# A change to a kernel

A Trainium2 kernel in raw Bass. Each change is traced through the code before it is run; then its result is given, and at the end why.

## The inputs

From the reference program:

~~~python
kernel_name = 'mk_adaln_attn_ffn_d1_seqx_r8_93ae92'
~~~

The reference program's inputs, by name, type and shape:

~~~text
x: float32 [128, 32, 128]
itok_B_0_2: int32 [128]
itok_B_0_63: int32 [128]
L0_cond_W1: float32 [128, 32]
L0_cond_b1: float32 [32]
L0_cond_v: float32 [32]
L0_attn_W_kv_down: float32 [128, 128]
L0_attn_W_k_up: float32 [128, 128]
L0_attn_W_v_up: float32 [128, 128]
L0_attn_W_q: float32 [128, 128]
L0_attn_W_q_rope: float32 [128, 32]
L0_attn_W_k_rope: float32 [128, 32]
L0_attn_W_o: float32 [128, 128]
L0_cond2_W: float32 [64, 128, 128]
L0_cond2_b: float32 [64, 128]
L0_ffn_gate_w: float32 [64, 128]
L0_ffn_gate_bias: float32 [64]
L0_ffn_We_gate: float32 [64, 128, 64]
L0_ffn_We_up: float32 [64, 128, 64]
L0_ffn_We_down: float32 [64, 64, 128]
L0_ffn_Ws_gate: float32 [128, 64]
L0_ffn_Ws_up: float32 [128, 64]
L0_ffn_Ws_down: float32 [64, 128]
~~~

## The kernel

This version passes the check below. Parts that the changes do not touch are left out, as marked.

~~~python
import numpy as np
import concourse.bass as bass
from concourse import mybir
from concourse.alu_op_type import AluOpType as ALU
from contextlib import ExitStack
F32 = mybir.dt.float32
F32R = mybir.dt.float32r
I32 = mybir.dt.int32
ACT = mybir.ActivationFunctionType
AX = mybir.AxisListType.X
P = 128
D = 128
SEQ = 32
NSEQ = 128
HEADS, HD = 16, 8
ROPE = 32
TOK = 512
NBLK = NSEQ * SEQ // TOK
TILES = TOK // P
SPT = P // SEQ
SPB = TOK // SEQ
CATS = 64
E, F = 64, 64
GROUPS, PER_GROUP, TOP_GROUPS, TOP_K = 8, 8, 4, 8
ROUTE_SCALE = 2.5
NPAIR = E // 2
UNITS = NPAIR + 1
ATT_SCALE = 1.0 / float(np.sqrt(HD + ROPE))
MASKED = -1.0e30
HG = 4
NG = HEADS // HG
VC = HD + 1
W_COLS, W_TOTAL = {}, 0
# ... lines 34 to 37 left out
C_COLS, C_TOTAL = {}, 0
# ... lines 39 to 44 left out
    def col(name):
        a, w = C_COLS[name]
        return c[:, a:a + w]
# ... lines 48 to 66 left out
def adaln_attention_moe(nc, x_tok, x_feat, prompt, cats, cond_w, cond_b, weights, consts, gate_bias,
                        we_gate, we_up, we_down, ws_gu, ws_down, out):
    ctx = ExitStack()
    with ctx:
        def sb(name, shape, dt=F32):
            return ctx.enter_context(nc.sbuf_tensor(name, shape, dt))
        def sem(name):
            return ctx.enter_context(nc.semaphore(name))
        w = sb("w", [P, W_TOTAL])
        c = sb("c", [P, C_TOTAL])
        W = {n: w[:, a:a + k] for n, (a, k) in W_COLS.items()}
        C = {n: c[:, a:a + k] for n, (a, k) in C_COLS.items()}
# ... lines 79 to 84 left out
        gbias = sb("gbias", [P, E])
# ... lines 86 to 89 left out
        small = sb("small", [P, 16])
        h_feat = sb("h_feat", [P, TOK])
        q_grp = sb("q_grp", [P, NG, TOK])
# ... lines 93 to 99 left out
        rope_mask = sb("rope_mask", [P, TILES, SEQ])
# ... lines 101 to 107 left out
        score = sb("score", [P, TILES, E])
        biased = sb("biased", [P, TILES, E])
        rt = sb("rt", [P, 3, TILES * E])
# ... lines 111 to 115 left out
        NCW = 4
        NH = 3
# ... lines 118 to 137 left out
        h_dram = nc.dram_tensor("pooled_scratch", [P, NSEQ * SEQ], F32).ap()
        cw_dram = nc.dram_tensor("cw_scratch", [E, NSEQ * SEQ], F32).ap()
        def bank(name):
            return ctx.enter_context(nc.psum_tensor(name, [P, 512], F32))
        A0, A1, A2 = bank("A0"), bank("A1"), bank("A2")
        G = [bank("G0"), bank("G1")]
        U = [bank("U0"), bank("U1")]
        Y = bank("Y")
        S = {}
        for name in """consts_in xf_in0 xf_in1 xt_in0 xt_in1 stage_in0 stage_in1 stage_in2 stage_in3
                small_in split_hi split_lo setup fold_ps folded cat_ps hidden_ps tanh_done score_ps pool_sub pool_exp
                pool_prob pooled_ps pooled_ready h_stored0 h_stored1
                h_in res_in krope_in wcat_in cw_stored y_free cwb_in0 cwb_in1 cwb_in2 cwb_in3
                q_ps rope_ps k_ps q_ready rot_ready rope_summed k_ready v_ps v_ready rope_score_ps rope_mask_ready
                score_tile_ps biased_tile sub_tile prob_tile probT_ps probT_ready av_ps att_ready attT_ps attT_ready
                wo_ps x2_ready c2tok_ps c2tok_ready c2_ps c2_ready gate_ps tanh_gate cw_ready cwT_ps cwT_ready
                dve_chain c_hi_ready c_lo_ready x2_moved gate_done silu_done up_done weighted hid_ready hi_ready
                lo_ready down_done y_ready sum_free""".split():
            S[name] = sem(name)
        stage_in = [S[f"stage_in{i}"] for i in range(4)]
        cwb_in = [S[f"cwb_in{i}"] for i in range(4)]
        def wait(eng, name, value):
            if not (isinstance(value, int) and value <= 0):
                eng.wait_ge(S[name], value)
        HALF = NBLK // 2
        CONSTS = 6 * 16
        NSPLIT = 24
        EARLY = 13
        CHAIN_SETUP = 13
        CHAIN_POOL = 10
        CHAIN_BASE = CHAIN_SETUP + CHAIN_POOL
        CHAIN = 30
        block = ctx.enter_context(nc.Block())
        @block.sync
        def _(sp):
# ... lines 173 to 176 left out
            def stage_load(i):
                if i >= 4:
                    sp.wait_ge(S["split_lo"], i - 3)
                if i < NSPLIT:
                    src = (we_gate, we_up, we_down)[i // 8][:, bass.ts(i % 8, TOK)]
                    sp.dma_start(stage[:, i % 4, :], src).then_inc(stage_in[i % 4], 16)
                else:
                    sp.dma_start(stage[:, 0, 0:2 * F], ws_gu).then_inc(stage_in[0], 16)
                    sp.dma_start(stage[0:F, 0, 2 * F:2 * F + D], ws_down).then_inc(S["small_in"], 16)
            def attention_loads(p, blk):
                if p == 0:
                    wait(sp, "wo_ps", blk)
                    sp.dma_start(h_feat[:, :], h_dram[:, bass.ds(blk * TOK, TOK)]).then_inc(S["h_in"], 16)
                    wait(sp, "x2_ready", blk)
                    sp.dma_start(xf[:, :], x_feat[:, bass.ds(blk * TOK, TOK)]).then_inc(S["res_in"], 16)
                elif p == 4:
                    sp.wait_ge(S["rope_summed"], blk + 1)
                    sp.dma_start(k_rope[:, :], rope_sum[ROPE:2 * ROPE, :]).then_inc(S["krope_in"], 16)
                elif 12 <= p < 20:
                    for s in range(2 * (p - 12), 2 * (p - 12) + 2):
                        cat = sp.value_load(cat_row[0:1, bass.ds(blk * SPB + s, 1)], min_val=0, max_val=CATS - 1)
                        if s == 0:
                            sp.wait_ge(S["score_tile_ps"], blk * TILES + TILES)
                        sp.dma_start(wcat[:, s, :], cond_w[bass.ds(cat * D, D), :]).then_inc(S["wcat_in"], 16)
                elif p == 32:
                    sp.wait_ge(S["cwT_ready"], blk + 1)
                    dst = cw_dram[:, bass.ds(blk * TOK, TOK)].rearrange("e (u two n) -> e u two n", two=2, n=P)
                    for i in range(2):
                        sp.dma_start(dst[:, :, i, :], cw_feat[E * i:E * i + E, :].rearrange("e (u n) -> e u n", n=P))\
                            .then_inc(S["cw_stored"], 16)
# ... lines 207 to 214 left out
                        .then_inc(S[f"xt_in{j}"], 16)
            for i in range(4, EARLY + 4):
                stage_load(i)
            for i in range(2):
                sp.wait_ge(S[f"h_stored{i}"], 16 * HALF)
            for p in range(UNITS):
                attention_loads(p, 0)
                if EARLY + 4 + p <= NSPLIT:
                    stage_load(EARLY + 4 + p)
            def experts_loads(b, following):
                for p in range(UNITS):
                    if following is not None:
                        attention_loads(p, following)
                    if p < NPAIR:
                        sp.wait_ge(S["weighted"], (b + 1) * NPAIR + max(0, p - NCW + 1))
                        if p == 0:
                            sp.wait_ge(S["cw_stored"], (b + 1) * 32)
                        src = cw_dram[2 * p:2 * p + 2, bass.ds(b * TOK, TOK)].unsqueeze(1).to_broadcast([2, F, TOK])
                        sp.dma_start(cwb[:, p % NCW, :], src).then_inc(cwb_in[p % NCW], 16)
# ... lines 234 to 238 left out
        @block.scalar
        def _(act):
            def attention_step(p, blk):
                if p < 4:
                    if p == 0:
                        act.wait_ge(S["q_ps"], blk + 1)
                    nc.scalar.mul(q_grp[:, p, :], A2[:, :], C["group"][:, p:p + 1]).then_inc(S["q_ready"], 1)
                elif p < 8:
                    s = p - 4
                    if s == 0:
                        act.wait_ge(S["v_ps"], blk + 1)
                    for r in range(HG):
                        src = A0[32 * s:32 * s + 32, :].rearrange("p (t c r d) -> p t c r d", t=TILES, c=NG, r=HG)
                        dst = v_blk[32 * r:32 * r + 32, :, s, :, r * VC:r * VC + HD]
                        last = nc.scalar.copy(dst, src[:, :, :, r, :])
                    last.then_inc(S["v_ready"], 1)
                elif p == 10:
                    for t in range(TILES):
                        act.wait_ge(S["sub_tile"], blk * TILES + t + 1)
                        nc.scalar.activation(s_t[:, t, :], s_t[:, t, :], ACT.Exp, scale=ATT_SCALE)\
                            .then_inc(S["prob_tile"], 1)
                elif 11 <= p < 15:
                    t = p - 11
                    act.wait_ge(S["probT_ps"], blk * TILES + t + 1)
                    if t >= 2:
                        act.wait_ge(S["av_ps"], blk * TILES + t - 1)
                    nc.scalar.copy(pt_sb[:, t % 2, :], A1[:, :]).then_inc(S["probT_ready"], 1)
                elif p == 16:
                    act.wait_ge(S["attT_ps"], blk + 1)
                    nc.scalar.copy(att_feat[:, :], A1[:, :]).then_inc(S["attT_ready"], 1)
                elif p == 18:
                    act.wait_ge(S["c2tok_ps"], blk + 1)
                    nc.scalar.copy(c2_tok, A1[:, :]).then_inc(S["c2tok_ready"], 1)
                elif p == 20:
                    act.wait_ge(S["gate_ps"], blk + 1)
                    nc.scalar.activation(score[:, :, :].rearrange("p t e -> p (t e)"), A2[:, 0:TILES * E], ACT.Tanh,
                                         scale=0.5).then_inc(S["tanh_gate"], 1)
                elif p == 28:
                    act.wait_ge(S["cwT_ps"], blk + 1)
                    wait(act, "cw_stored", blk * 32)
                    nc.scalar.copy(cw_feat[:, :], A0[:, 0:TOK // 2]).then_inc(S["cwT_ready"], 1)
            def switch(blk):
                wait(act, "gate_done", blk * UNITS)
                act.wait_ge(S["c2_ready"], blk + 1)
                nc.scalar.copy(c_hi[:, :], c2[:, :]).then_inc(S["c_hi_ready"], 1)
            def split(i):
                act.wait_ge(stage_in[i % 4], 16 * (i // 4 + 1))
                if i < NSPLIT:
                    hi = (wg_hi, wu_hi, wd_hi)[i // 8]
                    nc.scalar.copy(hi[:, 4 * (i % 8):4 * (i % 8) + 4, :].rearrange("p a b -> p (a b)"),
                                   stage[:, i % 4, :]).then_inc(S["split_hi"], 1)
                else:
                    act.wait_ge(S["small_in"], 16)
                    nc.scalar.copy(wg_hi[:, NPAIR, :], stage[:, 0, 0:2 * F])
                    nc.scalar.copy(wd_hi[0:F, NPAIR, :], stage[0:F, 0, 2 * F:2 * F + D]).then_inc(S["split_hi"], 1)
# ... lines 294 to 316 left out
            for i in range(NBLK):
                split(next(splits))
                act.wait_ge(S["pooled_ps"], i + 1)
                if i >= 2:
                    act.wait_ge(S[f"h_stored{i % 2}"], 16 * (i // 2))
                nc.scalar.copy(pooled[:, i % 2, :], (A0, A1)[i % 2][:, :]).then_inc(S["pooled_ready"], 1)
                act.wait_ge(S["pooled_ready"], i + 1)
                act.dma_start(h_dram[:, bass.ts(i, TOK)], pooled[:, i % 2, :]).then_inc(S[f"h_stored{i % 2}"], 16)
# ... lines 325 to 360 left out
        def _(pool):
            def attention_step(p, blk):
                if p == 1:
                    pool.wait_ge(S["rot_ready"], blk + 1)
                    nc.gpsimd.tensor_add(rope_sum[:, :], rot[:, 0, :], rot[:, 1, :]).then_inc(S["rope_summed"], 1)
                elif 6 <= p < 10:
                    t = p - 6
                    pool.wait_ge(S["biased_tile"], blk * TILES + t + 1)
                    s = s_t[:, t, :].rearrange("p (h k) -> p h k", k=SEQ)
                    nc.gpsimd.tensor_sub(s, s, head_max[:, t, :].unsqueeze(2).to_broadcast([P, HEADS, SEQ]))\
                        .then_inc(S["sub_tile"], 1)
            def split(i):
                pool.wait_ge(S["split_hi"], i + 1)
                if i < NSPLIT:
                    hi, lo = ((wg_hi, wg_lo), (wu_hi, wu_lo), (wd_hi, wd_lo))[i // 8]
                    hi, lo = (a[:, 4 * (i % 8):4 * (i % 8) + 4, :].rearrange("p a b -> p (a b)") for a in (hi, lo))
                    nc.gpsimd.tensor_sub(lo, stage[:, i % 4, :], hi.bitcast(F32)).then_inc(S["split_lo"], 1)
                else:
                    nc.gpsimd.tensor_sub(wg_lo[:, NPAIR, :], stage[:, 0, 0:2 * F], wg_hi[:, NPAIR, :].bitcast(F32))
                    nc.gpsimd.tensor_sub(wd_lo[0:F, NPAIR, :], stage[0:F, 0, 2 * F:2 * F + D],
                                         wd_hi[0:F, NPAIR, :].bitcast(F32)).then_inc(S["split_lo"], 1)
            pool.memset(pool_pt[:, :, :, :, :], 0.0)
            nc.gpsimd.memset(v_blk[:, :, :, :, :], 0.0).then_inc(S["setup"], 1)
            pool.wait_ge(S["setup"], 1)
            v_ones = v_blk[:, :, :, :, :].rearrange("p t s c m -> p (t s c) m")
            for r in range(HG):
                last = nc.gpsimd.memset(v_ones[32 * r:32 * r + 32, :, r * VC + HD:r * VC + VC], 1.0)
            last.then_inc(S["setup"], 1)
            pool.wait_ge(S["setup"], 2)
            for i in range(EARLY):
                split(i)
            for p in range(UNITS):
                attention_step(p, 0)
                if EARLY + p <= NSPLIT:
                    split(EARLY + p)
            def experts(b, following):
                for p in range(UNITS):
                    pool.wait_ge(S["hi_ready"], b * UNITS + p + 1)
                    if p >= NH:
                        pool.wait_ge(S["down_done"], b * UNITS + p - NH + 1)
                    n = P if p < NPAIR else F
                    nc.gpsimd.tensor_sub(hid_lo[0:n, p % NH, :], hid[0:n, p % NH, :],
                                         hid_hi[0:n, p % NH, :].bitcast(F32)).then_inc(S["lo_ready"], 1)
                    if following is not None:
                        attention_step(p, following)
            with pool.Fori(0, NBLK - 1) as b:
                experts(b, b + 1)
            experts(NBLK - 1, None)
        @block.vector
        def _(dve):
            steps = [0]
            def chain(ins, blk):
                steps[0] += 1
                ins.then_inc(S["dve_chain"], 1)
                dve.wait_ge(S["dve_chain"], CHAIN_BASE + blk * CHAIN + steps[0])
            def attention_step(p, blk):
                if p == 0:
                    steps[0] = 0
                    dve.wait_ge(S["rope_ps"], blk + 1)
                    for i in range(2):
                        rows = slice(2 * ROPE * i, 2 * ROPE * (i + 1))
                        last = nc.vector.tensor_mul(
                            rot[:, i, :].rearrange("p (s t) -> p s t", t=SEQ),
                            A0[rows, :].rearrange("p (s t) -> p s t", t=SEQ),
                            C["rotary"][rows].unsqueeze(1).to_broadcast([2 * ROPE, SPB, SEQ]))
                    last.then_inc(S["rot_ready"], 1)
                elif 1 <= p < 5:
                    h = p - 1
                    if h == 0:
                        dve.wait_ge(S["k_ps"], blk + 1)
                    nc.vector.tensor_scalar(k_blk[:, h, :], A1[:, :], C["head_of_group"][:, h:h + 1], None, ALU.mult)\
                        .then_inc(S["k_ready"], 1)
                    if h == 3:
                        dve.wait_ge(S["rope_score_ps"], blk + 1)
                        nc.vector.tensor_add(rope_mask[:, :, :],
                                             A2[:, 0:TILES * SEQ].rearrange("p (t k) -> p t k", k=SEQ),
                                             C["causal"].unsqueeze(1).to_broadcast([P, TILES, SEQ]))\
                            .then_inc(S["rope_mask_ready"], 1)
                elif p < 9:
                    t = p - 5
                    if t == 0:
                        dve.wait_ge(S["rope_mask_ready"], blk + 1)
                    dve.wait_ge(S["score_tile_ps"], blk * TILES + t + 1)
                    s = s_t[:, t, :].rearrange("p (h k) -> p h k", k=SEQ)
                    chain(nc.vector.tensor_add(s, (A2, A1)[t % 2][:, :].rearrange("p (h k) -> p h k", k=SEQ),
                                               rope_mask[:, t, :].unsqueeze(1).to_broadcast([P, HEADS, SEQ])), blk)
                    nc.vector.tensor_reduce(head_max[:, t, :], s, AX, ALU.max).then_inc(S["biased_tile"], 1)
                elif 12 <= p < 16:
                    t = p - 12
                    ps = (A0, A2)[t % 2][:, 0:HEADS * VC].rearrange("p (h m) -> p h m", m=VC)
                    dve.wait_ge(S["av_ps"], blk * TILES + t + 1)
                    chain(nc.vector.reciprocal(rden[:, t, :], ps[:, :, HD]), blk)
                    nc.vector.tensor_mul(att[:, t, :, :], ps[:, :, 0:HD],
                                         rden[:, t, :].unsqueeze(2).to_broadcast([P, HEADS, HD]))\
                        .then_inc(S["att_ready"], 1)
                elif p == 17:
                    wait(dve, "x2_moved", blk)
                    dve.wait_ge(S["res_in"], 16 * blk + 16)
                    dve.wait_ge(S["wo_ps"], blk + 1)
                    nc.vector.tensor_add(x2_next[:, :], A0[:, :], xf[:, :]).then_inc(S["x2_ready"], 1)
                elif p == 19:
                    dve.wait_ge(S["c2_ps"], blk + 1)
                    nc.vector.tensor_add(c2[:, :].rearrange("p (s t) -> p s t", t=SEQ),
                                         A0[:, :].rearrange("p (s t) -> p s t", t=SEQ),
                                         cat_bias[:, bass.ds(blk * SPB, SPB)].unsqueeze(2).to_broadcast([P, SPB, SEQ]))\
                        .then_inc(S["c2_ready"], 1)
                elif 21 <= p < 28:
                    (routing_scores, routing_pairs, routing_compare, routing_groups, routing_top, routing_chosen,
                     routing_weights)[p - 21](blk)
                    if p == 27:
                        assert steps[0] == CHAIN, steps[0]
            flat = biased[:, :, :].rearrange("p t (g e) -> p (t g) e", e=PER_GROUP)
            TG = TILES * GROUPS
            rest = rt[:, 0, :].rearrange("p (t e) -> p t e", e=E)
            def sorted_pair(level, which):
                width, at = PER_GROUP >> (level + 1), TG * (PER_GROUP - (PER_GROUP >> level))
                return rt[:, which, at:at + TG * width].rearrange("p (n w) -> p n w", w=width), width
            def routing_scores(blk):
                dve.wait_ge(S["tanh_gate"], blk + 1)
                chain(nc.vector.tensor_scalar(score[:, :, :], score[:, :, :], 0.5, 0.5, ALU.mult, ALU.add), blk)
                chain(nc.vector.tensor_add(biased[:, :, :], score[:, :, :],
                                           gbias[:, :].unsqueeze(1).to_broadcast([P, TILES, E])), blk)
                (large, width), (little, _) = sorted_pair(0, 0), sorted_pair(0, 1)
                nc.vector.tensor_tensor(large, flat[:, :, 0:width], flat[:, :, width:2 * width], ALU.max)
                chain(nc.vector.tensor_tensor(little, flat[:, :, 0:width], flat[:, :, width:2 * width], ALU.min), blk)
            def routing_pairs(blk):
                for level in (1, 2):
                    (large, width), (little, _) = sorted_pair(level, 0), sorted_pair(level, 1)
                    (v, _), (low, _) = sorted_pair(level - 1, 0), sorted_pair(level - 1, 1)
                    other = rt[:, 2, 0:TG * width].rearrange("p (n w) -> p n w", w=width)
                    nc.vector.tensor_tensor(large, v[:, :, 0:width], v[:, :, width:2 * width], ALU.max)
                    nc.vector.tensor_tensor(little, v[:, :, 0:width], v[:, :, width:2 * width], ALU.min)
                    chain(nc.vector.tensor_tensor(other, low[:, :, 0:width], low[:, :, width:2 * width], ALU.max), blk)
                    chain(nc.vector.tensor_tensor(little, little, other, ALU.max), blk)
            def routing_compare(blk):
                (large, _), (little, _) = sorted_pair(2, 0), sorted_pair(2, 1)
                chain(nc.vector.tensor_add(best[:, :, :].rearrange("p t g -> p (t g)"), large[:, :, 0], little[:, :, 0]),
                      blk)
                wide = [P, TILES, GROUPS, GROUPS]
                mine, others = best[:, :, :].unsqueeze(3).to_broadcast(wide), best[:, :, :].unsqueeze(2).to_broadcast(wide)
                above, ties = (rt[:, i, :].rearrange("p (t g o) -> p t g o", g=GROUPS, o=GROUPS) for i in (0, 1))
                nc.vector.tensor_tensor(above, others, mine, ALU.is_gt)
                chain(nc.vector.tensor_tensor(ties, others, mine, ALU.is_equal), blk)
            def routing_groups(blk):
                lower = C["lower"].unsqueeze(1).to_broadcast([P, TILES, GROUPS * GROUPS])
                tie_rows = rt[:, 1, :].rearrange("p (t n) -> p t n", n=GROUPS * GROUPS)
                chain(nc.vector.tensor_mul(tie_rows, tie_rows, lower), blk)
                chain(nc.vector.tensor_add(rt[:, 0, :], rt[:, 0, :], rt[:, 1, :]), blk)
                rank = rt[:, 2, 0:TG]
                chain(nc.vector.tensor_reduce(rank, rt[:, 0, :].rearrange("p (n o) -> p n o", o=GROUPS), AX, ALU.add), blk)
                chain(nc.vector.tensor_scalar(rank, rank, float(TOP_GROUPS), MASKED, ALU.is_ge, ALU.mult), blk)
                chain(nc.vector.tensor_add(flat, flat, rank.unsqueeze(2).to_broadcast([P, TG, PER_GROUP])), blk)
            def routing_top(blk):
                for t in range(TILES):
                    last = nc.vector.max(best[:, t, :], biased[:, t, :])
                chain(last, blk)
            def routing_chosen(blk):
                for t in range(TILES):
                    last = nc.vector.match_replace(rest[:, t, :], best[:, t, :], biased[:, t, :], -3.0e38)
                chain(last, blk)
                chain(nc.vector.tensor_tensor(rest, rest, biased[:, :, :], ALU.not_equal), blk)
            def routing_weights(blk):
                chain(nc.vector.tensor_mul(rest, rest, score[:, :, :]), blk)
                chain(nc.vector.tensor_reduce(small[:, 0:TILES], rest, AX, ALU.add), blk)
                chain(nc.vector.tensor_scalar_add(small[:, 0:TILES], small[:, 0:TILES], 1e-20), blk)
                chain(nc.vector.reciprocal(small[:, 4:4 + TILES], small[:, 0:TILES]), blk)
                chain(nc.vector.tensor_scalar_mul(small[:, 4:4 + TILES], small[:, 4:4 + TILES], ROUTE_SCALE), blk)
                nc.vector.tensor_mul(cw[:, :, :], rest, small[:, 4:4 + TILES].unsqueeze(2).to_broadcast([P, TILES, E]))\
                    .then_inc(S["cw_ready"], 1)
            def setup(ins):
                steps[0] += 1
                ins.then_inc(S["dve_chain"], 1)
                dve.wait_ge(S["dve_chain"], steps[0])
# ... lines 534 to 559 left out
            def half(a, j):
                return a[:, HALF * TILES * j:HALF * TILES * (j + 1)]
            def over_row(a):
                return a.unsqueeze(2).to_broadcast([P, HALF * TILES, SEQ])
# ... lines 564 to 586 left out
                    last.then_inc(S["pool_prob"], 1)
            assert steps[0] == CHAIN_BASE, steps[0]
            for p in range(UNITS):
                attention_step(p, 0)
            def switch(blk):
                dve.wait_ge(S["c_hi_ready"], blk + 1)
                nc.vector.tensor_sub(c_lo[:, :], c2[:, :], c_hi[:, :].bitcast(F32)).then_inc(S["c_lo_ready"], 1)
# ... lines 594 to 621 left out
        def _(pe):
            def mm(dst, lhsT, rhs, **k):
                k.setdefault("start", True)
                k.setdefault("stop", True)
                return nc.tensor.matmul(dst, lhsT, rhs, **k)
            def attention_step(p, blk):
                if p == 0:
                    pe.wait_ge(S["h_in"], blk * 16 + 16)
                    mm(A2[:, :], W["q"], h_feat[:, :]).then_inc(S["q_ps"], 1)
                    wait(pe, "cwT_ready", blk)
                    mm(A0[:, :], rope_w[:, :], h_feat[:, :]).then_inc(S["rope_ps"], 1)
                    mm(A1[:, :], k_w[:, :], h_feat[:, :]).then_inc(S["k_ps"], 1)
                elif p == 4:
                    pe.wait_ge(S["rot_ready"], blk + 1)
                    pe.wait_ge(S["q_ready"], blk * NG + NG)
                    pe.wait_ge(S["krope_in"], blk * 16 + 16)
# ... lines 638 to 642 left out
                        last = mm(A2[32 * r:32 * r + 32, bass.ts(t, SEQ)], rope_sum[0:ROPE, bass.ts(s, SEQ)],
                                  k_rope[:, bass.ts(s, SEQ)])
                    last.then_inc(S["rope_score_ps"], 1)
                elif 5 <= p < 9:
                    t = p - 5
                    if t == 0:
                        pe.wait_ge(S["rope_mask_ready"], blk + 1)
                        pe.wait_ge(S["k_ready"], blk * HG + HG)
# ... lines 651 to 654 left out
                            tok = bass.ts(t * SPT + r, SEQ)
                            last = mm((A2, A1)[t % 2][32 * r:32 * r + 32, bass.ts(g, P)], q_grp[:, g, tok], k_blk[:, :, tok])
                    last.then_inc(S["score_tile_ps"], 1)
                if 11 <= p < 15:
                    t = p - 11
                    pe.wait_ge(S["prob_tile"], blk * TILES + t + 1)
                    if t == 0:
                        pe.wait_ge(S["biased_tile"], blk * TILES + TILES)
                    else:
                        pe.wait_ge(S["probT_ready"], blk * TILES + t)
                    for g in range(NG):
                        last = nc.tensor.transpose(A1[:, bass.ts(g, P)], s_t[:, t, bass.ts(g, P)], C["ident"])
                    last.then_inc(S["probT_ps"], 1)
                if 12 <= p < 16:
                    t = p - 12
                    pe.wait_ge(S["probT_ready"], blk * TILES + t + 1)
                    if t == 0:
                        pe.wait_ge(S["v_ready"], blk * TILES + TILES)
# ... lines 673 to 676 left out
                            last = mm((A0, A2)[t % 2][32 * r:32 * r + 32, bass.ts(g, HG * VC)],
                                      pt_sb[:, t % 2, g * P + 32 * r:g * P + 32 * r + 32], v_blk[:, t, r, g, :])
                    last.then_inc(S["av_ps"], 1)
                elif p == 16:
                    pe.wait_ge(S["att_ready"], blk * TILES + TILES)
                    for t in range(TILES):
                        last = nc.tensor.transpose(A1[:, bass.ts(t, P)], att[:, t, :, :].rearrange("p h d -> p (h d)"),
                                                   C["ident"])
                    last.then_inc(S["attT_ps"], 1)
                elif p == 17:
                    pe.wait_ge(S["attT_ready"], blk + 1)
                    mm(A0[:, :], W["o"], att_feat[:, :]).then_inc(S["wo_ps"], 1)
                elif p == 18:
                    pe.wait_ge(S["x2_ready"], blk + 1)
                    pe.wait_ge(S["wcat_in"], blk * (16 * SPB) + 16 * SPB)
                    for s in range(SPB):
                        t, r = divmod(s, SPT)
                        last = mm(A1[32 * r:32 * r + 32, bass.ts(t, D)], x2_next[:, bass.ts(s, SEQ)], wcat[:, s, :])
                    last.then_inc(S["c2tok_ps"], 1)
                elif p == 19:
                    pe.wait_ge(S["c2tok_ready"], blk + 1)
                    for t in range(TILES):
                        last = nc.tensor.transpose(A0[:, bass.ts(t, P)], c2_tok[:, bass.ts(t, D)], C["ident"])
                    last.then_inc(S["c2_ps"], 1)
                elif p == 20:
                    pe.wait_ge(S["c2_ready"], blk + 1)
                    for t in range(TILES):
                        last = mm(A2[:, bass.ts(t, E)], c2[:, bass.ts(t, P)], W["gate"])
                    last.then_inc(S["gate_ps"], 1)
                elif p == 28:
                    pe.wait_ge(S["cw_ready"], blk + 1)
                    for t in range(0, TILES, 2):
                        last = nc.tensor.transpose(A0[:, bass.ts(t // 2, P)], cw[:, t:t + 2, :].rearrange("p t e -> p (t e)"),
# ... lines 710 to 745 left out
            def three(dst, w_hi, w_lo, m_hi, m_lo, first, final):
                mm(dst, w_hi, m_hi, start=first, stop=False)
                mm(dst, w_lo, m_hi, start=False, stop=False)
                return mm(dst, w_hi, m_lo, start=False, stop=final)
# ... lines 750 to 778 left out
def kernel(x, itok_B_0_2, itok_B_0_63, L0_cond_W1, L0_cond_b1, L0_cond_v, L0_attn_W_kv_down, L0_attn_W_k_up,
# ... lines 780 to 784 left out
    def swapped(a):
        a = np.asarray(a)
        return np.concatenate([a, a[:, ROPE // 2:], a[:, :ROPE // 2]], 1)
    def experts_in(a):
        return np.ascontiguousarray(np.transpose(np.asarray(a), (1, 0, 2)).reshape(D, E * F))
    tokens = np.asarray(x).reshape(NSEQ * SEQ, D)
    arrays = {
# ... lines 792 to 797 left out
        "weights": np.concatenate([np.asarray(a) for a in (
            np.asarray(L0_attn_W_kv_down).T, L0_attn_W_q, L0_attn_W_k_up, L0_attn_W_v_up, swapped(L0_attn_W_k_rope),
            L0_attn_W_o, swapped(L0_attn_W_q_rope), L0_cond_W1, np.tile(np.asarray(L0_cond_b1), TILES)[:, None],
            np.tile(np.asarray(L0_cond_v), TILES)[:, None], np.asarray(L0_ffn_gate_w).T)], 1),
# ... lines 802 to 811 left out
    for name, a in arrays.items():
        a = np.ascontiguousarray(a)
        feeds[f"in_{name}"] = a
        args.append(nc.dram_tensor(f"in_{name}", a.shape, mybir.dt.from_np(a.dtype), kind="ExternalInput").ap())
    result = nc.dram_tensor("out_feat", (D, NSEQ * SEQ), F32, kind="ExternalOutput").ap()
# ... lines 817 to 820 left out
~~~

## The check

Each version is built for the chip and then run in the instruction-level simulator with its race detector on. The run must end, and the outputs must be finite and agree with the reference within bounds. A version can fail by a data race, a semaphore race, a deadlock, NaN or inf, wrong values, a read of memory that it has not written, or a refusal by the build. The simulator fills memory that was never written with NaN and refuses most reads of bytes that still belong to an earlier tile.

## Change 1, to the kernel above

~~~diff
--- before.py
+++ after.py
@@ -150,7 +150,7 @@
                 h_in res_in krope_in wcat_in cw_stored y_free cwb_in0 cwb_in1 cwb_in2 cwb_in3
                 q_ps rope_ps k_ps q_ready rot_ready rope_summed k_ready v_ps v_ready rope_score_ps rope_mask_ready
                 score_tile_ps biased_tile sub_tile prob_tile probT_ps probT_ready av_ps att_ready attT_ps attT_ready
-                wo_ps x2_ready c2tok_ps c2tok_ready c2_ps c2_ready gate_ps tanh_gate cw_ready cwT_ps cwT_ready
+                wo_ps x2_ready c2tok_ps c2tok_ready c2_ps c2_ready gate_ps tanh_gate score_ready biased_ready compared beaten_ready cw_ready cwT_ps cwT_ready
                 dve_chain c_hi_ready c_lo_ready x2_moved gate_done silu_done up_done weighted hid_ready hi_ready
                 lo_ready down_done y_ready sum_free""".split():
             S[name] = sem(name)
@@ -166,7 +166,8 @@
         CHAIN_SETUP = 13
         CHAIN_POOL = 10
         CHAIN_BASE = CHAIN_SETUP + CHAIN_POOL
-        CHAIN = 30
+        CHAIN = 24
+        CWT = 31
         block = ctx.enter_context(nc.Block())
         @block.sync
         def _(sp):
@@ -185,15 +186,16 @@
                     sp.dma_start(stage[0:F, 0, 2 * F:2 * F + D], ws_down).then_inc(S["small_in"], 16)
             def attention_loads(p, blk):
                 if p == 0:
-                    wait(sp, "wo_ps", blk)
-                    sp.dma_start(h_feat[:, :], h_dram[:, bass.ds(blk * TOK, TOK)]).then_inc(S["h_in"], 16)
+                    if not isinstance(blk, int):
+                        wait(sp, "wo_ps", blk)
+                        sp.dma_start(h_feat[:, :], h_dram[:, bass.ds(blk * TOK, TOK)]).then_inc(S["h_in"], 16)
                     wait(sp, "x2_ready", blk)
                     sp.dma_start(xf[:, :], x_feat[:, bass.ds(blk * TOK, TOK)]).then_inc(S["res_in"], 16)
                 elif p == 4:
                     sp.wait_ge(S["rope_summed"], blk + 1)
                     sp.dma_start(k_rope[:, :], rope_sum[ROPE:2 * ROPE, :]).then_inc(S["krope_in"], 16)
-                elif 12 <= p < 20:
-                    for s in range(2 * (p - 12), 2 * (p - 12) + 2):
+                elif 13 <= p < 21:
+                    for s in range(2 * (p - 13), 2 * (p - 13) + 2):
                         cat = sp.value_load(cat_row[0:1, bass.ds(blk * SPB + s, 1)], min_val=0, max_val=CATS - 1)
                         if s == 0:
                             sp.wait_ge(S["score_tile_ps"], blk * TILES + TILES)
@@ -215,12 +217,16 @@
                         .then_inc(S[f"xt_in{j}"], 16)
             for i in range(4, EARLY + 4):
                 stage_load(i)
-            for i in range(2):
-                sp.wait_ge(S[f"h_stored{i}"], 16 * HALF)
+            sp.wait_ge(S["hidden_ps"], 2)
+            attention_loads(0, 0)
+            attention_loads(4, 0)
             for p in range(UNITS):
-                attention_loads(p, 0)
                 if EARLY + 4 + p <= NSPLIT:
                     stage_load(EARLY + 4 + p)
+                if p > 4:
+                    attention_loads(p, 0)
+            for i in range(2):
+                sp.wait_ge(S[f"h_stored{i}"], 16 * (HALF + i - 1))
             def experts_loads(b, following):
                 for p in range(UNITS):
                     if following is not None:
@@ -239,12 +245,12 @@
         @block.scalar
         def _(act):
             def attention_step(p, blk):
-                if p < 4:
-                    if p == 0:
+                if 1 <= p < 5:
+                    if p == 1:
                         act.wait_ge(S["q_ps"], blk + 1)
-                    nc.scalar.mul(q_grp[:, p, :], A2[:, :], C["group"][:, p:p + 1]).then_inc(S["q_ready"], 1)
-                elif p < 8:
-                    s = p - 4
+                    nc.scalar.mul(q_grp[:, p - 1, :], A2[:, :], C["group"][:, p - 1:p]).then_inc(S["q_ready"], 1)
+                elif 5 <= p < 9:
+                    s = p - 5
                     if s == 0:
                         act.wait_ge(S["v_ps"], blk + 1)
                     for r in range(HG):
@@ -257,23 +263,27 @@
                         act.wait_ge(S["sub_tile"], blk * TILES + t + 1)
                         nc.scalar.activation(s_t[:, t, :], s_t[:, t, :], ACT.Exp, scale=ATT_SCALE)\
                             .then_inc(S["prob_tile"], 1)
-                elif 11 <= p < 15:
-                    t = p - 11
+                elif 12 <= p < 16:
+                    t = p - 12
                     act.wait_ge(S["probT_ps"], blk * TILES + t + 1)
                     if t >= 2:
                         act.wait_ge(S["av_ps"], blk * TILES + t - 1)
                     nc.scalar.copy(pt_sb[:, t % 2, :], A1[:, :]).then_inc(S["probT_ready"], 1)
-                elif p == 16:
+                elif p == 17:
                     act.wait_ge(S["attT_ps"], blk + 1)
                     nc.scalar.copy(att_feat[:, :], A1[:, :]).then_inc(S["attT_ready"], 1)
-                elif p == 18:
+                elif p == 19:
                     act.wait_ge(S["c2tok_ps"], blk + 1)
                     nc.scalar.copy(c2_tok, A1[:, :]).then_inc(S["c2tok_ready"], 1)
-                elif p == 20:
+                elif p == 21:
                     act.wait_ge(S["gate_ps"], blk + 1)
                     nc.scalar.activation(score[:, :, :].rearrange("p t e -> p (t e)"), A2[:, 0:TILES * E], ACT.Tanh,
                                          scale=0.5).then_inc(S["tanh_gate"], 1)
-                elif p == 28:
+                    act.wait_ge(S["tanh_gate"], blk + 1)
+                    nc.scalar.activation(score[:, :, :].rearrange("p t e -> p (t e)"),
+                                         score[:, :, :].rearrange("p t e -> p (t e)"), ACT.Copy, bias=0.5,
+                                         scale=0.5).then_inc(S["score_ready"], 1)
+                elif p == CWT:
                     act.wait_ge(S["cwT_ps"], blk + 1)
                     wait(act, "cw_stored", blk * 32)
                     nc.scalar.copy(cw_feat[:, :], A0[:, 0:TOK // 2]).then_inc(S["cwT_ready"], 1)
@@ -317,8 +327,11 @@
             for i in range(NBLK):
                 split(next(splits))
                 act.wait_ge(S["pooled_ps"], i + 1)
-                if i >= 2:
-                    act.wait_ge(S[f"h_stored{i % 2}"], 16 * (i // 2))
+                if i == 0:
+                    nc.scalar.copy(h_feat[:, :], A0[:, :]).then_inc(S["pooled_ready"], 1)
+                    continue
+                if i >= 3:
+                    act.wait_ge(S[f"h_stored{i % 2}"], 16 * ((i - 1) // 2))
                 nc.scalar.copy(pooled[:, i % 2, :], (A0, A1)[i % 2][:, :]).then_inc(S["pooled_ready"], 1)
                 act.wait_ge(S["pooled_ready"], i + 1)
                 act.dma_start(h_dram[:, bass.ts(i, TOK)], pooled[:, i % 2, :]).then_inc(S[f"h_stored{i % 2}"], 16)
@@ -369,6 +382,15 @@
                     s = s_t[:, t, :].rearrange("p (h k) -> p h k", k=SEQ)
                     nc.gpsimd.tensor_sub(s, s, head_max[:, t, :].unsqueeze(2).to_broadcast([P, HEADS, SEQ]))\
                         .then_inc(S["sub_tile"], 1)
+                elif p == 22:
+                    pool.wait_ge(S["score_ready"], blk + 1)
+                    nc.gpsimd.tensor_add(biased[:, :, :], score[:, :, :],
+                                         gbias[:, :].unsqueeze(1).to_broadcast([P, TILES, E])).then_inc(S["biased_ready"], 1)
+                elif p == 25:
+                    pool.wait_ge(S["compared"], blk + 1)
+                    tie_rows = rt[:, 1, :].rearrange("p (t n) -> p t n", n=GROUPS * GROUPS)
+                    nc.gpsimd.tensor_mul(tie_rows, tie_rows, C["lower"].unsqueeze(1).to_broadcast([P, TILES, GROUPS * GROUPS]))
+                    nc.gpsimd.tensor_add(rt[:, 0, :], rt[:, 0, :], rt[:, 1, :]).then_inc(S["beaten_ready"], 1)
             def split(i):
                 pool.wait_ge(S["split_hi"], i + 1)
                 if i < NSPLIT:
@@ -430,14 +452,13 @@
                         dve.wait_ge(S["k_ps"], blk + 1)
                     nc.vector.tensor_scalar(k_blk[:, h, :], A1[:, :], C["head_of_group"][:, h:h + 1], None, ALU.mult)\
                         .then_inc(S["k_ready"], 1)
-                    if h == 3:
-                        dve.wait_ge(S["rope_score_ps"], blk + 1)
-                        nc.vector.tensor_add(rope_mask[:, :, :],
-                                             A2[:, 0:TILES * SEQ].rearrange("p (t k) -> p t k", k=SEQ),
-                                             C["causal"].unsqueeze(1).to_broadcast([P, TILES, SEQ]))\
-                            .then_inc(S["rope_mask_ready"], 1)
-                elif p < 9:
-                    t = p - 5
+                elif p == 5:
+                    dve.wait_ge(S["rope_score_ps"], blk + 1)
+                    nc.vector.tensor_add(rope_mask[:, :, :], A2[:, 0:TILES * SEQ].rearrange("p (t k) -> p t k", k=SEQ),
+                                         C["causal"].unsqueeze(1).to_broadcast([P, TILES, SEQ]))\
+                        .then_inc(S["rope_mask_ready"], 1)
+                elif 6 <= p < 10:
+                    t = p - 6
                     if t == 0:
                         dve.wait_ge(S["rope_mask_ready"], blk + 1)
                     dve.wait_ge(S["score_tile_ps"], blk * TILES + t + 1)
@@ -445,67 +466,60 @@
                     chain(nc.vector.tensor_add(s, (A2, A1)[t % 2][:, :].rearrange("p (h k) -> p h k", k=SEQ),
                                                rope_mask[:, t, :].unsqueeze(1).to_broadcast([P, HEADS, SEQ])), blk)
                     nc.vector.tensor_reduce(head_max[:, t, :], s, AX, ALU.max).then_inc(S["biased_tile"], 1)
-                elif 12 <= p < 16:
-                    t = p - 12
+                elif 13 <= p < 17:
+                    t = p - 13
                     ps = (A0, A2)[t % 2][:, 0:HEADS * VC].rearrange("p (h m) -> p h m", m=VC)
                     dve.wait_ge(S["av_ps"], blk * TILES + t + 1)
                     chain(nc.vector.reciprocal(rden[:, t, :], ps[:, :, HD]), blk)
                     nc.vector.tensor_mul(att[:, t, :, :], ps[:, :, 0:HD],
                                          rden[:, t, :].unsqueeze(2).to_broadcast([P, HEADS, HD]))\
                         .then_inc(S["att_ready"], 1)
-                elif p == 17:
+                elif p == 18:
                     wait(dve, "x2_moved", blk)
                     dve.wait_ge(S["res_in"], 16 * blk + 16)
                     dve.wait_ge(S["wo_ps"], blk + 1)
                     nc.vector.tensor_add(x2_next[:, :], A0[:, :], xf[:, :]).then_inc(S["x2_ready"], 1)
-                elif p == 19:
+                elif p == 20:
                     dve.wait_ge(S["c2_ps"], blk + 1)
                     nc.vector.tensor_add(c2[:, :].rearrange("p (s t) -> p s t", t=SEQ),
                                          A0[:, :].rearrange("p (s t) -> p s t", t=SEQ),
                                          cat_bias[:, bass.ds(blk * SPB, SPB)].unsqueeze(2).to_broadcast([P, SPB, SEQ]))\
                         .then_inc(S["c2_ready"], 1)
-                elif 21 <= p < 28:
-                    (routing_scores, routing_pairs, routing_compare, routing_groups, routing_top, routing_chosen,
-                     routing_weights)[p - 21](blk)
-                    if p == 27:
-                        assert steps[0] == CHAIN, steps[0]
+                elif p in ROUTING:
+                    ROUTING[p](blk)
             flat = biased[:, :, :].rearrange("p t (g e) -> p (t g) e", e=PER_GROUP)
             TG = TILES * GROUPS
             rest = rt[:, 0, :].rearrange("p (t e) -> p t e", e=E)
             def sorted_pair(level, which):
                 width, at = PER_GROUP >> (level + 1), TG * (PER_GROUP - (PER_GROUP >> level))
                 return rt[:, which, at:at + TG * width].rearrange("p (n w) -> p n w", w=width), width
-            def routing_scores(blk):
-                dve.wait_ge(S["tanh_gate"], blk + 1)
-                chain(nc.vector.tensor_scalar(score[:, :, :], score[:, :, :], 0.5, 0.5, ALU.mult, ALU.add), blk)
-                chain(nc.vector.tensor_add(biased[:, :, :], score[:, :, :],
-                                           gbias[:, :].unsqueeze(1).to_broadcast([P, TILES, E])), blk)
+            def routing_pairs(blk):
+                dve.wait_ge(S["biased_ready"], blk + 1)
                 (large, width), (little, _) = sorted_pair(0, 0), sorted_pair(0, 1)
                 nc.vector.tensor_tensor(large, flat[:, :, 0:width], flat[:, :, width:2 * width], ALU.max)
                 chain(nc.vector.tensor_tensor(little, flat[:, :, 0:width], flat[:, :, width:2 * width], ALU.min), blk)
-            def routing_pairs(blk):
-                for level in (1, 2):
-                    (large, width), (little, _) = sorted_pair(level, 0), sorted_pair(level, 1)
-                    (v, _), (low, _) = sorted_pair(level - 1, 0), sorted_pair(level - 1, 1)
-                    other = rt[:, 2, 0:TG * width].rearrange("p (n w) -> p n w", w=width)
-                    nc.vector.tensor_tensor(large, v[:, :, 0:width], v[:, :, width:2 * width], ALU.max)
-                    nc.vector.tensor_tensor(little, v[:, :, 0:width], v[:, :, width:2 * width], ALU.min)
-                    chain(nc.vector.tensor_tensor(other, low[:, :, 0:width], low[:, :, width:2 * width], ALU.max), blk)
-                    chain(nc.vector.tensor_tensor(little, little, other, ALU.max), blk)
-            def routing_compare(blk):
+                merge(1, blk)
+            def merge(level, blk):
+                (large, width), (little, _) = sorted_pair(level, 0), sorted_pair(level, 1)
+                (v, _), (low, _) = sorted_pair(level - 1, 0), sorted_pair(level - 1, 1)
+                other = rt[:, 2, 0:TG * width].rearrange("p (n w) -> p n w", w=width)
+                nc.vector.tensor_tensor(large, v[:, :, 0:width], v[:, :, width:2 * width], ALU.max)
+                nc.vector.tensor_tensor(little, v[:, :, 0:width], v[:, :, width:2 * width], ALU.min)
+                chain(nc.vector.tensor_tensor(other, low[:, :, 0:width], low[:, :, width:2 * width], ALU.max), blk)
+                chain(nc.vector.tensor_tensor(little, little, other, ALU.max), blk)
+            def routing_sums(blk):
+                merge(2, blk)
                 (large, _), (little, _) = sorted_pair(2, 0), sorted_pair(2, 1)
                 chain(nc.vector.tensor_add(best[:, :, :].rearrange("p t g -> p (t g)"), large[:, :, 0], little[:, :, 0]),
                       blk)
+            def routing_compare(blk):
                 wide = [P, TILES, GROUPS, GROUPS]
                 mine, others = best[:, :, :].unsqueeze(3).to_broadcast(wide), best[:, :, :].unsqueeze(2).to_broadcast(wide)
                 above, ties = (rt[:, i, :].rearrange("p (t g o) -> p t g o", g=GROUPS, o=GROUPS) for i in (0, 1))
                 nc.vector.tensor_tensor(above, others, mine, ALU.is_gt)
-                chain(nc.vector.tensor_tensor(ties, others, mine, ALU.is_equal), blk)
+                nc.vector.tensor_tensor(ties, others, mine, ALU.is_equal).then_inc(S["compared"], 1)
             def routing_groups(blk):
-                lower = C["lower"].unsqueeze(1).to_broadcast([P, TILES, GROUPS * GROUPS])
-                tie_rows = rt[:, 1, :].rearrange("p (t n) -> p t n", n=GROUPS * GROUPS)
-                chain(nc.vector.tensor_mul(tie_rows, tie_rows, lower), blk)
-                chain(nc.vector.tensor_add(rt[:, 0, :], rt[:, 0, :], rt[:, 1, :]), blk)
+                dve.wait_ge(S["beaten_ready"], blk + 1)
                 rank = rt[:, 2, 0:TG]
                 chain(nc.vector.tensor_reduce(rank, rt[:, 0, :].rearrange("p (n o) -> p n o", o=GROUPS), AX, ALU.add), blk)
                 chain(nc.vector.tensor_scalar(rank, rank, float(TOP_GROUPS), MASKED, ALU.is_ge, ALU.mult), blk)
@@ -519,14 +533,17 @@
                     last = nc.vector.match_replace(rest[:, t, :], best[:, t, :], biased[:, t, :], -3.0e38)
                 chain(last, blk)
                 chain(nc.vector.tensor_tensor(rest, rest, biased[:, :, :], ALU.not_equal), blk)
+                chain(nc.vector.tensor_mul(rest, rest, score[:, :, :]), blk)
             def routing_weights(blk):
-                chain(nc.vector.tensor_mul(rest, rest, score[:, :, :]), blk)
                 chain(nc.vector.tensor_reduce(small[:, 0:TILES], rest, AX, ALU.add), blk)
-                chain(nc.vector.tensor_scalar_add(small[:, 0:TILES], small[:, 0:TILES], 1e-20), blk)
+                chain(nc.vector.tensor_scalar(small[:, 0:TILES], small[:, 0:TILES], 1e-20, 1.0 / ROUTE_SCALE, ALU.add,
+                                              ALU.mult), blk)
                 chain(nc.vector.reciprocal(small[:, 4:4 + TILES], small[:, 0:TILES]), blk)
-                chain(nc.vector.tensor_scalar_mul(small[:, 4:4 + TILES], small[:, 4:4 + TILES], ROUTE_SCALE), blk)
                 nc.vector.tensor_mul(cw[:, :, :], rest, small[:, 4:4 + TILES].unsqueeze(2).to_broadcast([P, TILES, E]))\
                     .then_inc(S["cw_ready"], 1)
+                assert steps[0] == CHAIN, steps[0]
+            ROUTING = {23: routing_pairs, 24: routing_sums, 25: routing_compare, 27: routing_groups, 28: routing_top,
+                       29: routing_chosen, 30: routing_weights}
             def setup(ins):
                 steps[0] += 1
                 ins.then_inc(S["dve_chain"], 1)
@@ -587,6 +604,9 @@
                     last.then_inc(S["pool_prob"], 1)
             assert steps[0] == CHAIN_BASE, steps[0]
             for p in range(UNITS):
+                if p == 6:
+                    for i in range(2):
+                        dve.wait_ge(S[f"h_stored{i}"], 16 * (HALF + i - 1))
                 attention_step(p, 0)
             def switch(blk):
                 dve.wait_ge(S["c_hi_ready"], blk + 1)
@@ -626,12 +646,15 @@
                 return nc.tensor.matmul(dst, lhsT, rhs, **k)
             def attention_step(p, blk):
                 if p == 0:
-                    pe.wait_ge(S["h_in"], blk * 16 + 16)
+                    if isinstance(blk, int):
+                        pe.wait_ge(S["pooled_ready"], NBLK)
+                    else:
+                        pe.wait_ge(S["h_in"], blk * 16)
                     mm(A2[:, :], W["q"], h_feat[:, :]).then_inc(S["q_ps"], 1)
                     wait(pe, "cwT_ready", blk)
                     mm(A0[:, :], rope_w[:, :], h_feat[:, :]).then_inc(S["rope_ps"], 1)
                     mm(A1[:, :], k_w[:, :], h_feat[:, :]).then_inc(S["k_ps"], 1)
-                elif p == 4:
+                elif p == 5:
                     pe.wait_ge(S["rot_ready"], blk + 1)
                     pe.wait_ge(S["q_ready"], blk * NG + NG)
                     pe.wait_ge(S["krope_in"], blk * 16 + 16)
@@ -643,8 +666,8 @@
                         last = mm(A2[32 * r:32 * r + 32, bass.ts(t, SEQ)], rope_sum[0:ROPE, bass.ts(s, SEQ)],
                                   k_rope[:, bass.ts(s, SEQ)])
                     last.then_inc(S["rope_score_ps"], 1)
-                elif 5 <= p < 9:
-                    t = p - 5
+                elif 6 <= p < 10:
+                    t = p - 6
                     if t == 0:
                         pe.wait_ge(S["rope_mask_ready"], blk + 1)
                         pe.wait_ge(S["k_ready"], blk * HG + HG)
@@ -655,8 +678,8 @@
                             tok = bass.ts(t * SPT + r, SEQ)
                             last = mm((A2, A1)[t % 2][32 * r:32 * r + 32, bass.ts(g, P)], q_grp[:, g, tok], k_blk[:, :, tok])
                     last.then_inc(S["score_tile_ps"], 1)
-                if 11 <= p < 15:
-                    t = p - 11
+                if 12 <= p < 16:
+                    t = p - 12
                     pe.wait_ge(S["prob_tile"], blk * TILES + t + 1)
                     if t == 0:
                         pe.wait_ge(S["biased_tile"], blk * TILES + TILES)
@@ -665,8 +688,8 @@
                     for g in range(NG):
                         last = nc.tensor.transpose(A1[:, bass.ts(g, P)], s_t[:, t, bass.ts(g, P)], C["ident"])
                     last.then_inc(S["probT_ps"], 1)
-                if 12 <= p < 16:
-                    t = p - 12
+                if 13 <= p < 17:
+                    t = p - 13
                     pe.wait_ge(S["probT_ready"], blk * TILES + t + 1)
                     if t == 0:
                         pe.wait_ge(S["v_ready"], blk * TILES + TILES)
@@ -677,33 +700,33 @@
                             last = mm((A0, A2)[t % 2][32 * r:32 * r + 32, bass.ts(g, HG * VC)],
                                       pt_sb[:, t % 2, g * P + 32 * r:g * P + 32 * r + 32], v_blk[:, t, r, g, :])
                     last.then_inc(S["av_ps"], 1)
-                elif p == 16:
+                elif p == 17:
                     pe.wait_ge(S["att_ready"], blk * TILES + TILES)
                     for t in range(TILES):
                         last = nc.tensor.transpose(A1[:, bass.ts(t, P)], att[:, t, :, :].rearrange("p h d -> p (h d)"),
                                                    C["ident"])
                     last.then_inc(S["attT_ps"], 1)
-                elif p == 17:
+                elif p == 18:
                     pe.wait_ge(S["attT_ready"], blk + 1)
                     mm(A0[:, :], W["o"], att_feat[:, :]).then_inc(S["wo_ps"], 1)
-                elif p == 18:
+                elif p == 19:
                     pe.wait_ge(S["x2_ready"], blk + 1)
                     pe.wait_ge(S["wcat_in"], blk * (16 * SPB) + 16 * SPB)
                     for s in range(SPB):
                         t, r = divmod(s, SPT)
                         last = mm(A1[32 * r:32 * r + 32, bass.ts(t, D)], x2_next[:, bass.ts(s, SEQ)], wcat[:, s, :])
                     last.then_inc(S["c2tok_ps"], 1)
-                elif p == 19:
+                elif p == 20:
                     pe.wait_ge(S["c2tok_ready"], blk + 1)
                     for t in range(TILES):
                         last = nc.tensor.transpose(A0[:, bass.ts(t, P)], c2_tok[:, bass.ts(t, D)], C["ident"])
                     last.then_inc(S["c2_ps"], 1)
-                elif p == 20:
+                elif p == 21:
                     pe.wait_ge(S["c2_ready"], blk + 1)
                     for t in range(TILES):
                         last = mm(A2[:, bass.ts(t, E)], c2[:, bass.ts(t, P)], W["gate"])
                     last.then_inc(S["gate_ps"], 1)
-                elif p == 28:
+                elif p == CWT:
                     pe.wait_ge(S["cw_ready"], blk + 1)
                     for t in range(0, TILES, 2):
                         last = nc.tensor.transpose(A0[:, bass.ts(t // 2, P)], cw[:, t:t + 2, :].rearrange("p t e -> p (t e)"),
~~~

### Trace

1. Hunks in order.
   - The semaphore list gains `score_ready biased_ready compared beaten_ready`.
   - `CHAIN` goes from 30 to 24, and `CWT = 31` is new.
   - SP skips the `h_feat` load for block 0, loads `wcat` at p 13..20, and moves the `xf` load of block 0 ahead of the `h_stored` waits and its `k_rope` load ahead of late stage loads. Its `h_stored` waits move and change value.
   - ACT shifts by one phase, adds an in-place `ACT.Copy` on `score`, and copies pooled block 0 from A0 to `h_feat`.
   - Pool gains p 22 (`biased`) and p 25 (`rt` rows 0 and 1).
   - DVE shifts by one, regroups the routing, and waits on `h_stored` at p 6 of block 0.
   - PE shifts by one and gates block 0 on `pooled_ready`.

2. Chain count. The old total was score tiles 4, reciprocals 4 and routing 3+4+2+5+1+2+5 = 22, which gives 30. The new routing is pairs 1+2 = 3, sums 2+1 = 3, compare 0, groups 3, top 1, chosen 3, weights 3, or 16. With 4+4 that is 24. `assert steps[0] == CHAIN` holds, and each `blk * CHAIN` threshold matches.

3. `h_stored` values. NBLK = 4096/512 = 8 and HALF = 4. Block 0 takes `continue`, so semaphore 0 receives i = 2, 4, 6, which is 48. Semaphore 1 receives i = 1, 3, 5, 7, which is 64. `16 * (HALF + i - 1)` gives 48 and 64. Reuse of `pooled`: i = 3 waits for 16 on semaphore 1 (store 1), i = 4 for 16 on semaphore 0 (store 2), i = 7 for 48 (stores 1, 3, 5). At most one store per semaphore is in flight, so no partial counts mix.

4. `h_feat` for block 0. ACT writes it with `.then_inc(S["pooled_ready"], 1)`, and the other seven passes also increment, so `pe.wait_ge(S["pooled_ready"], NBLK)` covers both that write and the last ACT reads of A0 and A1. For block 1, SP waits `wo_ps` 1, then loads, and PE waits `h_in` 16 × 1. Block 7 needs 112, and seven loads have been made. `following` is `b + 1` from `Fori`, not an int, so the symbolic branch is taken there. The count agrees.

5. Early `xf` and `k_rope` loads. Does `hidden_ps >= 2` cover every earlier reader of `xf`? Those readers are in left-out lines, so this is unseen. Does `attention_loads(4, 0)` deadlock against stage loads? `rope_summed` needs Pool p 1, which follows `split(13)`. Stage loads up to 16 are already issued, and load 13 waits only for `split_lo` 10. `rot_ready` needs PE p 0 and DVE p 0. Load 17 then needs `split_lo` 14, given by `split(13)`. Load 24 needs `split_lo` 21 from Pool p 7, which depends on DVE p 6 and 7 and not on load 24. No cycle appears in the printed lines; the ACT interleaving is left out.

6. Phase shift. PE p 5 waits `q_ready` (ACT p 1..4) and `krope_in` (SP p 4). DVE p 5 waits `rope_score_ps`, PE p 6 waits `rope_mask_ready`, Pool p 6..9 waits `biased_tile` from DVE p 6..9, and ACT p 10 waits `sub_tile`. Next come PE p 12..15, ACT p 12..15, PE p 13..16 and DVE p 13..16. Then PE 17, ACT 17, PE 18, DVE 18, PE 19, ACT 19, PE 20, DVE 20, PE 21, ACT 21, Pool 22, DVE 23. Each edge goes to the same or a later phase. `cw_ready` comes at 30, PE and ACT use it at 31, and SP stores at 32 = UNITS - 1. The expert halves are partly left out. The order is consistent.

7. `score`. ACT writes Tanh, increments `tanh_gate`, and waits `tanh_gate` at `blk + 1` before the in-place Copy with scale 0.5 and bias 0.5. That wait orders the same-engine read. `score_ready` releases Pool, and DVE reads `score` after `biased_ready`, so it is ordered transitively. The next block's Tanh follows DVE's chained multiply through c2_ready and `gate_ps`.

8. `biased` and constants. Pool reads `gbias` and `C["lower"]`; all operands are SBUF, legal for Pool. DVE consumed these constants before, and Pool's `score_ready` is reached through DVE's `c2_ready`, which carries DVE's earlier order. The DVE chains on `biased` precede the next `c2_ready`, so Pool's next write cannot overtake them. This one is closed by `dve.wait_ge(S["biased_ready"], blk + 1)` in the forward direction.

9. Weights arithmetic. (sum + 1e-20) × 1/2.5, then reciprocal, gives 2.5/sum, equal to the old form. `rest * score` is chained before the reduction. `merge(1)` and `merge(2)` keep the old chains.

10. Pool p 25. The lines are
   `nc.gpsimd.tensor_mul(tie_rows, tie_rows, C["lower"]...)`
   `nc.gpsimd.tensor_add(rt[:, 0, :], rt[:, 0, :], rt[:, 1, :]).then_inc(S["beaten_ready"], 1)`.
   `tie_rows` is `rt[:, 1, :]`, 4 × 64 = 256 fp32 per partition. The add reads every byte the multiply has just written. What separates them? The multiply carries no `then_inc`, and no `pool.wait_ge` stands between them. The removed DVE form had `chain(nc.vector.tensor_mul(tie_rows, ...))`, which incremented and waited before the add; that wait went with the move.

11. Does Pool program order suffice? The Trainium skill (GPSIMD Engine Reference) states that consecutive Pool instructions are no barrier between cores, and that core k starts instruction N+1 once its own share of N is finished. Here both instructions cover the same 128 partitions, so each core reads only its own partitions. The page's stale-read warning concerns partitions of a different core. It does not say that a core's own last write has landed before its next read; it ties landing in SBUF to completion, which a semaphore wait observes. The kernel itself uses such a wait on Pool: `memset(v_blk)...then_inc(S["setup"], 1)` followed by `pool.wait_ge(S["setup"], 1)` before the overlapping `v_ones` memsets on the same cores. So the pair has no semaphore order; only per-core order may protect it.

12. Remaining Pool and DVE edges. `compared` is on the second compare, the same idiom as the paired max/min before a chain. `beaten_ready` gates the DVE reduction of `rt[:, 0, :]`. `rank` in `rt[:, 2]` touches no Pool bytes. DVE p 6 waits both `h_stored` before the first `s_t` write.

13. Weighing. Counts, thresholds and phases agree throughout. The fault met first, if the detector requires a wait for dependent Pool instructions, is the unordered read-after-write of `rt[:, 1, :]` at p 25 of block 0. If per-core order is accepted, no printed line breaks. The forecast leans to a data race there, with a pass as a substantial alternative.

Verdict before the run: it fails with a data race (chance of passing: 45 in 100).

### Result

The version failed with a data race.

~~~text
RaceCondition: Single-core race (core 0)
READ(rt) without proper synchronization with prior op WRITE(rt) which is Pool instruction #44, but this READ is only synchronized with Pool instructions through #43.
Prior Instruction I-1807 :  PL TensorTensor wait:S[compared]>=1 out=[dt.float32@rt_set+256:[[768, 128], [1, 256]]] in=[dt.float32@rt_set+256:[[768, 128], [1, 256]], dt.float32@c_set+299:[[364, 128], [0, 4], [1, 64]]] op=AluOpType.mult 
Current Instruction I-1808 :  PL TensorTensor out=[dt.float32@rt_set:[[768, 128], [1, 256]]] in=[dt.float32@rt_set:[[768, 128], [1, 256]], dt.float32@rt_set+256:[[768, 128], [1, 256]]] op=AluOpType.add  update:S[beaten_ready]++1
~~~

## Trying a fix

Step 10 found it. Pool #44 (I-1807) is the multiply into `tie_rows`; the add I-1808 reads the same 256 fp32 of `rt` row 1, ordered only through #43. The repair supplies the multiply's own increment and a Pool wait for `blk + 1`.

~~~diff
--- before.py
+++ after.py
@@ -153,5 +153,5 @@
                 wo_ps x2_ready c2tok_ps c2tok_ready c2_ps c2_ready gate_ps tanh_gate score_ready biased_ready compared beaten_ready cw_ready cwT_ps cwT_ready
                 dve_chain c_hi_ready c_lo_ready x2_moved gate_done silu_done up_done weighted hid_ready hi_ready
-                lo_ready down_done y_ready sum_free""".split():
+                lo_ready down_done y_ready sum_free ties_lowered""".split():
             S[name] = sem(name)
         stage_in = [S[f"stage_in{i}"] for i in range(4)]
@@ -390,5 +390,7 @@
                     pool.wait_ge(S["compared"], blk + 1)
                     tie_rows = rt[:, 1, :].rearrange("p (t n) -> p t n", n=GROUPS * GROUPS)
-                    nc.gpsimd.tensor_mul(tie_rows, tie_rows, C["lower"].unsqueeze(1).to_broadcast([P, TILES, GROUPS * GROUPS]))
+                    nc.gpsimd.tensor_mul(tie_rows, tie_rows, C["lower"].unsqueeze(1).to_broadcast([P, TILES, GROUPS * GROUPS]))\
+                        .then_inc(S["ties_lowered"], 1)
+                    pool.wait_ge(S["ties_lowered"], blk + 1)
                     nc.gpsimd.tensor_add(rt[:, 0, :], rt[:, 0, :], rt[:, 1, :]).then_inc(S["beaten_ready"], 1)
             def split(i):
~~~

The add now starts only after the multiply completes. `ties_lowered` rises once per block and is waited at `blk + 1`, so all eight blocks match, and the wait depends only on the preceding Pool instruction, so it adds no cycle. The chain count is untouched. What remains is a fault hidden behind this one: the later phases, the `Fori` blocks and the left-out lines, where buffers may share bytes. A pass is likely. Chance of passing: 82 in 100.

The patched version passed the check.

The run confirms that the increment and the wait order the pair and that no second fault was hidden behind it. The patched version was not run on a chip. The patch cures the fault: each block adds one increment and waits for `blk + 1`. It keeps the masking on Pool and gives up only the overlap of the multiply and the add across Pool's cores. The printed Pool code shows no other such pair.

## Why change 1 failed

The rule comes from the message: a Pool read of the bytes of a preceding Pool write needs a wait or an explicit drain, program order being insufficient for the checker. Before the change `chain(...)` supplied that wait on DVE.

Whether a chip would be harmed is unclear: both operands start at the same partition, so each core reads only what it wrote, and the Trainium skill's stale-read warning (GPSIMD Engine Reference) covers partitions that a different core wrote.

The trace in hindsight. The forecast before the first run was right, and for the right cause. Step 10 decided it. Step 11 left open whether per-core program order suffices; the message settles that for the checker, not for the chip. Step 11 is wrong to say that the `v_ones` memsets run "on the same cores" as the memset of `v_blk`. A Pool compute instruction counts its cores from the start partition of its operand, so for r = 1 to 3 the memset that starts at partition `32 * r` reaches its partitions through other cores than the full memset did. For r = 1 to 3 the `setup` wait there guards against two cores on the same partitions, so those three memsets are no precedent for a pair whose operands all start at partition 0.

Step 8 says "DVE consumed these constants before"; that is true only of the version before the change, where the first printed DVE reads of `gbias` and of `C["lower"]` stood in the removed routing lines, after `c2_ready`. In block 0 the only waits printed between `c2_ready` and those reads are `tanh_gate` and the `chain` waits, and `tanh_gate` also precedes `score_ready`, so the order that served DVE reaches Pool. The wait on the loads themselves is not printed; the patched version keeps both Pool reads and passes.

Step 6 says "Each edge goes to the same or a later phase", which overlooks one edge: SP issues the last two `wcat` loads at p 20, while PE waits for all of `wcat_in` at p 19. The gap is as old as the first kernel (p 19 and p 18 there), and the patched version keeps it.

Step 5 rested on left-out lines for the `xf` readers and the ACT interleaving; the patched version keeps that reordering unchanged and passes.

To carry over. When dependent operations move from a chained DVE sequence to Pool, check that before each Pool instruction that reads an earlier Pool write there stands an explicit drain or a wait that can pass only once that write has completed, since the chain's wait does not move along. One such wait may serve several reads.
